# A change to a kernel

A Trainium2 kernel in Tile. Each change is traced through the code before it is run; then its result is given, and at the end why.

## The inputs

The reference program's inputs, by name, type and shape:

~~~text
x: float32 [3125, 256]
src: int32 [53125]
dst: int32 [53125]
edge_weight: float32 [53125]
L0_gnn_W0: float32 [128, 256]
L0_gnn_b0: float32 [128]
L0_gnn_W1: float32 [128, 128]
L0_gnn_b1: float32 [128]
L0_mix_wq: float32 [256, 256]
L0_mix_wk: float32 [256, 256]
L0_mix_wv: float32 [256, 256]
L0_mix_wo: float32 [256, 256]
L0_mix_bo: float32 [256]
L0_mix_ln_k_g: float32 [64]
L0_mix_ln_k_b: float32 [64]
L0_mix_ln_v_g: float32 [64]
L0_mix_ln_v_b: float32 [64]
L0_ffn_gate_w: float32 [256, 8]
L0_ffn_gate_b: float32 [8]
L0_ffn_w1: float32 [8, 256, 1024]
L0_ffn_b1: float32 [8, 1024]
L0_ffn_w2: float32 [8, 1024, 256]
L0_ffn_b2: float32 [8, 256]
~~~

## The kernel

This version passes the check below. Parts that the changes do not touch are left out, as marked.

~~~python
from contextlib import ExitStack
import concourse.bass as bass
import concourse.tile as tile
from concourse import mybir
from concourse.masks import make_identity
from concourse._compat import with_exitstack
FP = mybir.dt.float32
BF = mybir.dt.bfloat16
I32 = mybir.dt.int32
AF = mybir.ActivationFunctionType
ALU = mybir.AluOpType
AX = mybir.AxisListType
PSUM = bass.MemoryType.PSUM
P = 128
N = 3125
D = 256
HD = 128
NE = 53125
NT = 25
NP = NT * P
LAST = N - (NT - 1) * P
SW = 512
STRIPS = [(0, 4), (4, 4), (8, 4), (12, 4), (16, 4), (20, 3), (23, 2)]
EL = 125
EK = NE // EL
EW = 5
NWIN = EK // EW
DUMP = NP * NP
GR = 5
NG = N // GR
GC = 125
NC = NG // GC
SLOT = 128
CA = NP // P
GP = GR * CA
GB = 16
NEXP = 8
CAP = 489
CT = [(j * P, min(P, CAP - j * P)) for j in range((CAP + P - 1) // P)]
F = 1024
FC = F // P
XROWS = NEXP * CAP
FAR = 1 << 20
XW = 2 * D + 2
EPS = 1e-5
FMAX = 3.4028234663852886e38
def rows_all(ap, offset, n):
    return bass.AP(tensor=ap.tensor, offset=ap.offset + offset, ap=[[0, P], [1, n]])
@with_exitstack
def gps_layer(ctx: ExitStack, tc: tile.TileContext, a: dict, out: bass.AP):
    nc = tc.nc
    adj = nc.dram_tensor("adj", [NP * NP + EW * P, 1], FP, kind="Internal").ap()
    keys = nc.dram_tensor("keys", [NE], FP, kind="Internal").ap()
    xbuf = nc.dram_tensor("xbuf", [XROWS, XW], FP, kind="Internal").ap()
    adj_rows = adj[0 : NP * NP].rearrange("(c r) one -> c (r one)", r=NP)
    const = ctx.enter_context(tc.tile_pool(name="const", bufs=1))
    keep = ctx.enter_context(tc.tile_pool(name="keep", bufs=1))
    small = ctx.enter_context(tc.tile_pool(name="small", bufs=3))
    ps_acc = ctx.enter_context(tc.tile_pool(name="ps_acc", bufs=4, space=PSUM))
    ps_mm = ctx.enter_context(tc.tile_pool(name="ps_mm", bufs=2, space=PSUM))
    def acc():
        return ps_acc.tile([P, SW], FP, tag="acc", name="acc")
    mm_pools = [ps_mm]
    def mm():
        mm_pools.append(mm_pools.pop(0))
        return mm_pools[-1].tile([P, SW], FP, tag="mm", name="mm")
    ident = const.tile([P, P], FP)
    make_identity(nc, ident)
    eps_t = const.tile([P, 1], FP)
    nc.vector.memset(eps_t, EPS)
    xa = keep.tile([P, NT, D], FP, tag="xa", name="xa")
    xn = keep.tile([P, NT, D], FP, tag="xn", name="xn")
    def load_tiles(dst, src, t0, t1):
        full = min(t1, NT - 1)
        if full > t0:
            nc.scalar.dma_start(
                dst[:, t0:full, :], src[t0 * P : full * P, :].rearrange("(t p) d -> p t d", p=P)
            )
        if t1 == NT:
            nc.scalar.dma_start(dst[:LAST, NT - 1, :], src[(NT - 1) * P : N, :])
    def inv_sqrt(dst, var, nt):
        v = small.tile([P, 4], FP, tag="nv", name="nv")[:, :nt]
        h = small.tile([P, 4], I32, tag="nh", name="nh")[:, :nt]
        t = small.tile([P, 4], FP, tag="nt", name="nt")[:, :nt]
        nc.vector.tensor_scalar(v, var, EPS, None, op0=ALU.add)
        nc.vector.tensor_scalar(h, v.bitcast(I32), 1, None, op0=ALU.arith_shift_right)
        nc.vector.tensor_scalar(
            dst.bitcast(I32), h, -1.0, float(0x5F3759DF), op0=ALU.mult, op1=ALU.add
        )
        for _ in range(3):
            nc.vector.scalar_tensor_tensor(t, dst, -0.5, dst, op0=ALU.mult, op1=ALU.mult)
            nc.vector.tensor_tensor(t, t, v, ALU.mult)
            nc.vector.scalar_tensor_tensor(dst, t, 1.5, dst, op0=ALU.add, op1=ALU.mult)
    def layer_norm(dst, src, nt):
        mv = small.tile([P, 4, 2], FP, tag="mv", name="mv")
        for j in range(nt):
            st = small.tile([P, 6], FP, tag="st", name="st")
            nc.vector.bn_stats(st, src[:, j, :])
            nc.vector.bn_aggr(mv[:, j, :], st)
        rs = small.tile([P, 4], FP, tag="rs", name="rs")
        nc.scalar.activation(rs[:, :nt], mv[:, :nt, 1], AF.Sqrt, bias=eps_t, scale=1.0)
        nc.vector.reciprocal(rs[:, :nt], rs[:, :nt])
        for j in range(nt):
# ... lines 104 to 106 left out
            )
    def transposed(dst, src, nt):
        for d in range(2):
            pt = mm()
            for j in range(nt):
                nc.tensor.transpose(
                    pt[:, j * P : (j + 1) * P], src[:, j, d * P : (d + 1) * P], ident
                )
            nc.scalar.copy(dst[:, d, : nt * P], pt[:, : nt * P])
    def softmax(dst, src, nt, w):
        mx = small.tile([P, 4], FP, tag="mx", name="mx")
# ... lines 118 to 122 left out
        sm = small.tile([P, 4], FP, tag="sm", name="sm")
# ... lines 124 to 128 left out
    def general():
        with ExitStack() as ph:
            build = ph.enter_context(tc.tile_pool(name="g_build", bufs=1))
            wide = ph.enter_context(tc.tile_pool(name="g_wide", bufs=4))
            junk = ph.enter_context(tc.tile_pool(name="g_junk", bufs=2))
            win = ph.enter_context(tc.tile_pool(name="g_win", bufs=4))
            zero = build.tile([P, NP], FP)
            nc.vector.memset(zero, 0.0)
            def key_of(dst, t_src, t_dst):
                ri = build.tile([EL, EK], I32, tag="ri", name="ri")
                ci = build.tile([EL, EK], I32, tag="ci", name="ci")
                nc.sync.dma_start(ri, t_src)
                nc.sync.dma_start(ci, t_dst)
                rf = build.tile([EL, EK], FP, tag="rf", name="rf")
                cf = build.tile([EL, EK], FP, tag="cf", name="cf")
                nc.vector.tensor_copy(rf, ri)
                nc.vector.tensor_copy(cf, ci)
                nc.vector.scalar_tensor_tensor(
                    dst, cf, float(NP), rf, op0=ALU.mult, op1=ALU.add
                )
            key_f = build.tile([EL, EK], FP)
            key_of(key_f, a["src"], a["dst"])
            nc.sync.dma_start(keys.rearrange("(p k) -> p k", k=EK), key_f)
            key_c = build.tile([EL, EK], FP)
            key_of(key_c, a["src_c"], a["dst_c"])
            di = build.tile([EL, EK], I32)
# ... lines 155 to 158 left out
            to_dump = build.tile([EL, EK], FP)
            nc.vector.tensor_copy(to_dump, di)
            nc.vector.tensor_sub(to_dump, to_dump, key_c)
            ei = build.tile([EL, EW * EL], I32)
            nc.gpsimd.iota(ei, pattern=[[1, EW * EL]], base=0, channel_multiplier=-1)
            later = build.tile([EL, EW * EL], BF)
            nc.vector.tensor_scalar(later, ei, 0.0, None, op0=ALU.is_gt)
            sums = build.tile([EL, EK], FP)
            idx = build.tile([EL, EK], I32)
# ... lines 168 to 172 left out
            def window(w):
                kb = wide.tile([P, EW * EL], FP, tag="kb", name="kb")
                vb = wide.tile([P, EW * EL], FP, tag="vb", name="vb")
                nc.sync.dma_start(kb, rows_all(keys, w * EW * EL, EW * EL))
                nc.sync.dma_start(vb, rows_all(a["edge_weight"], w * EW * EL, EW * EL))
                seen = win.tile([EL, EW], FP, tag="seen", name="seen")
                for j in range(EW):
# ... lines 180 to 182 left out
                    jk = junk.tile([EL, EW * EL], FP, tag="jk", name="jk")
# ... lines 184 to 188 left out
                    jb = junk.tile([EL, EW * EL], BF, tag="jb", name="jb")
# ... lines 190 to 214 left out
    g_pool = att_scope.enter_context(tc.tile_pool(name="g_pool", bufs=1, side="right"))
    att = att_scope.enter_context(tc.tile_pool(name="att", bufs=1, side="right"))
    g = g_pool.tile([P, NT, HD], FP)
    xnT = att.tile([P, 2, NP], FP)
    w_kv = att.tile([P, 2, 2 * D], FP)
    w_q = att.tile([P, 2, D], FP)
    w_o = att.tile([P, 2, D], FP)
    ln_g = att.tile([P, 8, 64], FP)
    ln_b = att.tile([P, 8, 64], FP)
    b_o = att.tile([P, D], FP)
    kvT = att.tile([P, 2, P], FP)
    kvo = att.tile([P, 2, D], FP)
    w_mix = att.tile([P, 2, D], FP)
    with ExitStack() as ph:
        build = ph.enter_context(tc.tile_pool(name="build", bufs=1))
        early = ExitStack()
        find = early.enter_context(tc.tile_pool(name="find", bufs=1))
        prep = early.enter_context(tc.tile_pool(name="prep", bufs=NC))
        tab_i = find.tile([EL, EK + 1], I32)
        tab = find.tile([EL, EK + 2], FP)
# ... lines 235 to 240 left out
        fi = find.tile([P, 1], I32)
        nc.gpsimd.iota(fi, pattern=[[0, 1]], base=0, channel_multiplier=EK)
        ti = find.tile([P, NG], I32)
        nc.gpsimd.iota(ti, pattern=[[GR, NG]], base=0, channel_multiplier=0)
        gi = find.tile([P, NC], I32)
        nc.gpsimd.iota(gi, pattern=[[GR * GC, NC]], base=0, channel_multiplier=GR)
        si = find.tile([P, P], I32)
        nc.gpsimd.iota(si, pattern=[[1, P]], base=0, channel_multiplier=0)
        thr = find.tile([P, NG], FP)
        nc.vector.tensor_copy(thr, ti)
        g_thr = build.tile([P, NC], FP)
        nc.vector.tensor_copy(g_thr, gi)
        steps_f = build.tile([P, P], FP)
        nc.vector.tensor_copy(steps_f, si)
        ones_f = find.tile([P, EK], FP)
# ... lines 256 to 259 left out
        part = find.tile([EL, NG], FP)
# ... lines 261 to 264 left out
        start = find.tile([GC, NC], FP)
        lt = find.tile([GC, EK], FP)
        first = find.tile([GC, NC], FP)
# ... lines 268 to 277 left out
        some = find.tile([GC, NC], FP)
# ... lines 279 to 284 left out
        start_i = find.tile([GC, NC], I32)
# ... lines 286 to 289 left out
        weights = a["edge_weight"].rearrange("(e one) -> e one", one=1)
        edge = build.tile([P, 4, NG], FP)
        matched = find.tile([GC, NC], FP)
        runs = []
        for c in range(NC):
            q = prep.tile([GC, 4, SLOT], FP, tag="q", name="q")
            ends = prep.tile([GC, 2, SLOT], I32, tag="ends", name="ends")
# ... lines 297 to 311 left out
        for c, (q, ends) in enumerate(runs):
            cut = prep.tile([GC, 2, SLOT], I32, tag="cut", name="cut")
# ... lines 314 to 324 left out
            hit = prep.tile([GC, SLOT], FP, tag="hit", name="hit")
# ... lines 326 to 339 left out
        total = mm()
        nc.tensor.matmul(total[:1, :NC], ones_f[:GC, 0:1], matched, start=True, stop=True)
        found = find.tile([1, 1], FP)
        nc.vector.tensor_reduce(found, total[:1, :NC], AX.X, ALU.add)
        found_i = keep.tile([1, 1], I32, tag="found", name="found")
        nc.vector.tensor_copy(found_i, found)
        early.close()
        ps_b = ph.enter_context(tc.tile_pool(name="ps_b", bufs=2, space=PSUM))
        sel = ph.enter_context(tc.tile_pool(name="sel", bufs=3))
        stage = ph.enter_context(tc.tile_pool(name="stage", bufs=2))
        def batch(g0):
            ng = min(GB, NG - g0)
            row, blk, cell, val = (edge[:, i, g0 : g0 + ng, None] for i in range(4))
            in_row = sel.tile([P, GB, GR], FP, tag="in_row", name="in_row")[:, :ng]
# ... lines 354 to 358 left out
            in_blk = sel.tile([P, GB, CA], FP, tag="in_blk", name="in_blk")[:, :ng]
# ... lines 360 to 363 left out
            lhs = sel.tile([P, GB, GR, CA], FP, tag="lhs", name="lhs")[:, :ng]
            nc.vector.tensor_tensor(
                lhs, in_row[:, :, :, None].to_broadcast([P, ng, GR, CA]),
                in_blk[:, :, None, :].to_broadcast([P, ng, GR, CA]), ALU.mult,
            )
            rhs = sel.tile([P, GB, P], FP, tag="rhs", name="rhs")[:, :ng]
# ... lines 370 to 373 left out
            st = stage.tile([P, GB, P], FP, tag="st", name="st_rows")
            for j0 in range(0, ng, 4):
                nj = min(4, ng - j0)
                k = g0 // 4 + j0 // 4
                p = ps_b.tile([P, SW], FP, tag="b", name="b") if k % 3 == 2 else acc()
                for j in range(nj):
                    nc.tensor.matmul(
                        p[:GP, j * P : (j + 1) * P], lhs[:, j0 + j], rhs[:, j0 + j],
                        start=True, stop=True,
                    )
                nc.scalar.copy(
                    st[:GP, j0 : j0 + nj, :],
                    p[:GP, : nj * P].rearrange("p (g b) -> p g b", b=P),
                )
            rows = adj[g0 * GP * P : (g0 + ng) * GP * P, :].rearrange(
                "(g p b) one -> p g (b one)", p=GP, b=P
            )
            nc.sync.dma_start(rows[:112], st[:112, :ng, :])
            nc.sync.dma_start(rows[112:GP], st[112:GP, :ng, :])
        nc.scalar.dma_start(w_kv, a["wkv"].rearrange("(c p) n -> p c n", p=P))
        nc.scalar.dma_start(w_q, a["wq"].rearrange("(c p) n -> p c n", p=P))
        nc.scalar.dma_start(w_o, a["woT"].rearrange("(c p) n -> p c n", p=P))
        nc.scalar.dma_start(b_o, rows_all(a["bo"], 0, D))
        for i, (gain, bias) in enumerate((("ln_k_g", "ln_k_b"), ("ln_v_g", "ln_v_b"))):
            for dst, name in ((ln_g, gain), (ln_b, bias)):
                v = a[name]
                nc.scalar.dma_start(
                    dst[:, 4 * i : 4 * i + 4, :],
                    bass.AP(tensor=v.tensor, offset=v.offset, ap=[[0, P], [0, 4], [1, 64]]),
                )
        nc.vector.memset(kvT, 0.0)
        for w in range(0, NG, GB):
            batch(w)
    found_v = nc.values_load(found_i[0:1, 0:1], min_val=0, max_val=NE)
    with tc.If(found_v < NE):
        general()
    w0T = const.tile([P, 2, HD], FP)
    nc.sync.dma_start(w0T, a["w0T"].rearrange("(c p) n -> p c n", p=P))
    w1T = const.tile([P, HD], FP)
    nc.sync.dma_start(w1T, a["w1T"])
    b0 = const.tile([P, 1], FP)
    nc.sync.dma_start(b0, a["b0"].rearrange("(p one) -> p one", one=1))
    b1 = const.tile([P, HD], FP)
    nc.sync.dma_start(b1, rows_all(a["b1"], 0, HD))
    gate_w = const.tile([P, 2, NEXP], FP)
    nc.sync.dma_start(gate_w, a["gate_w"].rearrange("(c p) n -> p c n", p=P))
    gate_b = const.tile([P, NEXP], FP)
    nc.sync.dma_start(gate_b, rows_all(a["gate_b"], 0, NEXP))
    f_b1 = const.tile([P, NEXP, FC], FP)
    nc.sync.dma_start(f_b1, a["f_b1"].rearrange("p (e f) -> p e f", f=FC))
    ones = const.tile([P, P], FP)
    nc.vector.memset(ones, 1.0)
    gate_c = const.tile([P, 2, NEXP], FP)
    pm = mm()
    for d in range(2):
        nc.tensor.matmul(pm[:, :NEXP], ones, gate_w[:, d, :], start=(d == 0), stop=(d == 1))
    nc.vector.scalar_tensor_tensor(
        gate_c, pm[:, None, :NEXP].to_broadcast([P, 2, NEXP]), -1.0 / D, gate_w,
        op0=ALU.mult, op1=ALU.add,
    )
    ri = const.tile([P, P], I32)
    nc.gpsimd.iota(ri, pattern=[[1, P]], base=0, channel_multiplier=-1)
    upto = const.tile([P, P], FP)
    nc.vector.tensor_scalar(upto, ri, 0.0, None, op0=ALU.is_ge)
    pi = const.tile([P, NEXP], I32)
    nc.gpsimd.iota(pi, pattern=[[-1, NEXP]], base=NEXP, channel_multiplier=0)
    rev = const.tile([P, NEXP], FP)
    nc.vector.tensor_copy(rev, pi)
    qi = const.tile([1, NEXP], I32)
    nc.gpsimd.iota(qi, pattern=[[CAP, NEXP]], base=-1, channel_multiplier=0)
    run = const.tile([P, NEXP], FP)
    nc.vector.memset(run, 0.0)
    nc.vector.tensor_copy(run[:1, :], qi)
    tok = const.tile([P, NT], I32)
    nc.gpsimd.iota(tok, pattern=[[P, NT]], base=0, channel_multiplier=1)
    s_idx = const.tile([P, NT], I32)
    gnn = ctx.enter_context(ExitStack())
    hold = gnn.enter_context(tc.tile_pool(name="hold", bufs=1))
    apool = gnn.enter_context(tc.tile_pool(name="apool", bufs=4))
    zpool = gnn.enter_context(tc.tile_pool(name="zpool", bufs=2))
    kvp = att_scope.enter_context(tc.tile_pool(name="kvp", bufs=2, side="right"))
    hT = hold.tile([P, 2, NP], FP)
    nc.vector.memset(hT[:, :, N:], 0.0)
    empty = hold.tile([P, XW], FP)
    nc.vector.memset(empty, 0.0)
    nc.vector.memset(empty[:, 2 * D + 1 : 2 * D + 2].bitcast(I32), NP)
    n = NEXP * CAP // P
    nc.gpsimd.dma_start(
        xbuf[: n * P, :].rearrange("(p t) d -> p t d", p=P),
        empty[:, None, :].to_broadcast([P, n, XW]),
    )
    nc.gpsimd.dma_start(xbuf[n * P :, :], empty[: NEXP * CAP - n * P, :])
    CH = 5
    def spmm(s, stationary, n, between=lambda i: None):
        t0, nt = STRIPS[s]
        c0, w = t0 * P, min(nt * P, N - t0 * P)
        ps = [acc() for _ in range(n)]
        for q in range(NT // CH):
            at = apool.tile([P, CH, SW], FP, tag="at", name="at")
            r0, full = q * CH * P, min(CH, (N - q * CH * P) // P)
            nc.sync.dma_start(
                at[:, :full, :w],
                adj_rows[r0 : r0 + full * P, c0 : c0 + w].rearrange("(c p) r -> p c r", p=P),
            )
            if full < CH:
                nc.sync.dma_start(at[:LAST, full, :w], adj_rows[r0 + full * P : N, c0 : c0 + w])
            for i in range(CH):
                c = q * CH + i
                k = P if c < NT - 1 else LAST
                for d in range(n):
                    nc.tensor.matmul(
                        ps[d][:, :w], stationary(c, d)[:k], at[:k, i, :w],
                        start=(c == 0), stop=(c == NT - 1),
                    )
            between(s * (NT // CH) + q)
        return ps
    ps_kv = att_scope.enter_context(tc.tile_pool(name="ps_kv", bufs=1, space=PSUM))
    pk = [ps_kv.tile([P, P], FP, tag=f"kv{hp}", name=f"pk{hp}") for hp in range(2)]
    def kv_tile(t):
        pkv = mm()
        for d in range(2):
            nc.tensor.matmul(
                pkv, xnT[:, d, t * P : (t + 1) * P], w_kv[:, d, :],
                start=(d == 0), stop=(d == 1),
            )
        p3 = pkv.rearrange("p (h d) -> p h d", d=64)
        mean = small.tile([P, 8], FP, tag="kmean", name="kmean")
        nc.vector.tensor_reduce(mean, p3, AX.X, ALU.add)
        nc.vector.tensor_scalar_mul(mean, mean, 1.0 / 64.0)
        kv = kvp.tile([P, 8, 64], FP, tag="kv", name="kv")
# ... lines 504 to 506 left out
        sq = kvp.tile([P, 8, 64], FP, tag="sq", name="sq")
        nc.scalar.activation(sq, kv, AF.Square, scale=0.125)
        rs = small.tile([P, 8], FP, tag="krs", name="krs")
        nc.vector.tensor_reduce(rs, sq, AX.X, ALU.add)
        nc.scalar.activation(rs, rs, AF.Sqrt, bias=eps_t, scale=1.0)
# ... lines 512 to 516 left out
        for hp in range(2):
# ... lines 518 to 520 left out
            )
    def mix_weights():
        for hp in range(2):
            for s in range(2):
# ... lines 525 to 530 left out
        for i in range(2):
# ... lines 532 to 537 left out
            nc.vector.tensor_copy(w_mix[:, i, :], p[:, :D])
    def mix_tiles(t0, nt):
        p = mm()
        for j in range(nt):
# ... lines 542 to 556 left out
    steps += [lambda t=t: mix_tiles(t, min(2, NT - t)) for t in range(0, NT, 2)]
    def beside(i):
        if i < len(steps) and steps[i]:
            steps[i]()
    for s, (t0, nt) in enumerate(STRIPS):
        c0, w = t0 * P, min(nt * P, N - t0 * P)
        ps = spmm(s, lambda c, d: xn[:, c, d * P : (d + 1) * P], 2, beside)
        nc.vector.tensor_copy(hT[:, 0, c0 : c0 + w], ps[0][:, :w])
        nc.scalar.copy(hT[:, 1, c0 : c0 + w], ps[1][:, :w])
        pg = mm()
        for j in range(nt):
            for d in range(2):
                nc.tensor.matmul(
                    pg[:, j * HD : (j + 1) * HD],
                    hT[:, d, c0 + j * P : c0 + (j + 1) * P], w0T[:, d, :],
                    start=(d == 0), stop=(d == 1),
                )
        nc.vector.tensor_copy(
            g[:, t0 : t0 + nt, :], pg[:, : nt * HD].rearrange("p (t d) -> p t d", d=HD)
        )
    late = keep.tile([P, NT, D], FP, tag="xn", name="late")
    s0, h_hi = late[:, :, :HD], late[:, :, HD:]
    def padded(p, t0, nt, func, **how):
        w = min(nt * P, N - t0 * P)
        zT = zpool.tile([P, SW], FP, tag="zT", name="zT")
        if w < nt * P:
            nc.vector.memset(zT[:, w : nt * P], 0.0)
        nc.scalar.activation(zT[:, :w], p[:, :w], func, **how)
        return zT
    for s, (t0, nt) in enumerate(STRIPS):
        (p,) = spmm(s, lambda c, d: g[:, c, :], 1, lambda i: beside(i + len(STRIPS) * NT // CH))
        zT = padded(p, t0, nt, AF.Identity, bias=b0, scale=1.0)
        pz = mm()
        for j in range(nt):
            nc.tensor.transpose(
                pz[:, j * P : (j + 1) * P], zT[:, j * P : (j + 1) * P], ident
            )
        softmax(
            s0[:, t0 : t0 + nt, :], pz[:, : nt * P].rearrange("p (t d) -> p t d", d=HD), nt, HD
        )
        lo = zpool.tile([P, 4, HD], FP, tag="lo", name="lo")
        for j in range(0, nt, 2):
            m = min(2, nt - j)
            t = t0 + j
            pt = mm()
            for i in range(m):
                for d in range(2):
                    nc.tensor.transpose(
                        pt[:, i * D + d * P : i * D + (d + 1) * P],
                        hT[:, d, (t + i) * P : (t + i + 1) * P], ident,
                    )
            h3 = pt[:, : m * D].rearrange("p (t d) -> p t d", d=D)
            nc.scalar.copy(h_hi[:, t : t + m, :], h3[:, :, HD:])
            nc.vector.tensor_tensor(
                lo[:, j : j + m, :], h3[:, :, :HD], s0[:, t : t + m, :], ALU.add
            )
        nc.scalar.activation(lo[:, :nt, :], lo[:, :nt, :], AF.Tanh)
        x = xa[:, t0 : t0 + nt, :HD]
        nc.vector.tensor_tensor(x, x, lo[:, :nt, :], ALU.add)
    att_scope.close()
    mm_pools.append(ctx.enter_context(tc.tile_pool(name="ps_m2", bufs=2, space=PSUM)))
    wts = ctx.enter_context(tc.tile_pool(name="wts", bufs=2, side="right"))
    def expert_weights(e):
        w1 = wts.tile([P, 2, F], FP, tag="w1", name="w1")
        nc.scalar.dma_start(w1, a["f_w1"][e].rearrange("(c p) f -> p c f", p=P))
        w2 = wts.tile([P, FC, D], FP, tag="w2", name="w2")
        nc.scalar.dma_start(w2, a["f_w2"][e].rearrange("(c p) d -> p c d", p=P))
        b2 = wts.tile([P, D], FP, tag="b2", name="b2")
        nc.scalar.dma_start(b2, rows_all(a["f_b2"], e * D, D))
        return w1, w2, b2
    ahead = [expert_weights(e) for e in range(2)]
    strip = gnn.enter_context(tc.tile_pool(name="strip", bufs=2))
    rpool = gnn.enter_context(tc.tile_pool(name="rpool", bufs=3))
    for s, (t0, nt) in enumerate(STRIPS):
        tiles = slice(t0, t0 + nt)
        def st(tag):
            return small.tile([P, 4, NEXP], FP, tag=tag, name=tag)[:, :nt, :]
        def st1(tag):
            return small.tile([P, 4], FP, tag=tag, name=tag)[:, :nt]
        def wide_(v):
            return v[:, :, None].to_broadcast([P, nt, NEXP])
        rows = rpool.tile([P, 4, XW], FP, tag="rows", name="rows")[:, :nt, :]
        x = rows[:, :, D : 2 * D]
        nc.scalar.copy(x[:, :, :HD], xa[:, tiles, :HD])
        nc.gpsimd.tensor_copy(rows[:, :, 2 * D + 1].bitcast(I32), tok[:, tiles])
        stats = small.tile([P, 4, 2, 6], FP, tag="stats", name="stats")
        for j in range(nt):
            nc.vector.bn_stats(stats[:, j, 0, :], x[:, j, :HD])
        (p,) = spmm(s, lambda c, d: s0[:, c, :], 1)
        zT = padded(p, t0, nt, AF.Copy)
        pz = mm()
        for j in range(nt):
            nc.tensor.matmul(
                pz[:, j * HD : (j + 1) * HD], zT[:, j * P : (j + 1) * P], w1T,
                start=True, stop=True,
            )
        s1 = strip.tile([P, 4, HD], FP, tag="s1", name="s1")[:, :nt, :]
        nc.vector.tensor_tensor(
            s1, pz[:, : nt * HD].rearrange("p (t d) -> p t d", d=HD),
            b1[:, None, :].to_broadcast([P, nt, HD]), ALU.add,
        )
        mx = st1("mx1")
        nc.vector.tensor_reduce(mx, s1, AX.X, ALU.max, negate=True)
        sm = st1("sm1")
        for j in range(nt):
            nc.scalar.activation(
                s1[:, j, :], s1[:, j, :], AF.Exp, bias=mx[:, j : j + 1], scale=1.0,
                accum_out=sm[:, j : j + 1],
            )
        nc.vector.reciprocal(sm, sm)
        for j in range(nt):
            nc.vector.scalar_tensor_tensor(
                s1[:, j, :], s1[:, j, :], sm[:, j : j + 1], h_hi[:, t0 + j, :],
                op0=ALU.mult, op1=ALU.add,
            )
        nc.scalar.activation(s1, s1, AF.Tanh)
        nc.vector.tensor_tensor(x[:, :, HD:], xa[:, tiles, HD:], s1, ALU.add)
        xT = strip.tile([P, 2, SW], FP, tag="xT", name="xT")
        transposed(xT, x, nt)
        pg = mm()
        for j in range(nt):
            for d in range(2):
                nc.tensor.matmul(
                    pg[:, j * NEXP : (j + 1) * NEXP], xT[:, d, j * P : (j + 1) * P],
                    gate_c[:, d, :], start=(d == 0), stop=(d == 1),
                )
        mv = small.tile([P, 4, 2], FP, tag="mv", name="mv")[:, :nt, :]
        for j in range(nt):
            nc.vector.bn_stats(stats[:, j, 1, :], x[:, j, HD:])
            nc.vector.bn_aggr(mv[:, j, :], stats[:, j, :, :])
        rs = st1("rs2")
        inv_sqrt(rs, mv[:, :, 1], nt)
        logit = st("logit")
        nc.vector.tensor_tensor(
            logit, pg[:, : nt * NEXP].rearrange("p (t e) -> p t e", e=NEXP), wide_(rs), ALU.mult
        )
        nc.vector.tensor_tensor(
            logit, logit, gate_b[:, None, :].to_broadcast([P, nt, NEXP]), ALU.add
        )
        top = st1("top")
        nc.vector.tensor_reduce(top, logit, AX.X, ALU.max)
        oh = st("oh")
        nc.vector.tensor_tensor(oh, logit, wide_(top), ALU.is_ge)
        nc.vector.tensor_tensor(oh, oh, rev[:, None, :].to_broadcast([P, nt, NEXP]), ALU.mult)
        first = st1("first")
        nc.vector.tensor_reduce(first, oh, AX.X, ALU.max)
        nc.vector.tensor_tensor(oh, oh, wide_(first), ALU.is_equal)
        pp = mm()[:, : nt * NEXP]
        p3 = pp.rearrange("p (t e) -> p t e", e=NEXP)
        nc.tensor.matmul(
            pp, ones, run[:, None, :].to_broadcast([P, nt, NEXP]), start=True, stop=False
        )
        for j in range(nt - 1):
            nc.tensor.matmul(
                p3[:, j + 1 :, :], ones,
                oh[:, j : j + 1, :].to_broadcast([P, nt - 1 - j, NEXP]), start=False, stop=False,
            )
        nc.tensor.matmul(pp, upto, oh, start=False, stop=True)
        nmr = st1("nmr")
        nc.vector.scalar_tensor_tensor(
            nmr, mv[:, :, 0], -1.0, rs, op0=ALU.mult, op1=ALU.mult
        )
        for j in range(nt):
            nc.scalar.activation(
                rows[:, j, :D], x[:, j, :], AF.Identity, bias=nmr[:, j : j + 1],
                scale=rs[:, j : j + 1],
            )
        nc.vector.tensor_tensor(logit, logit, wide_(top), ALU.subtract)
        nc.scalar.activation(logit, logit, AF.Exp)
        end = st1("end")
        nc.vector.tensor_scalar(
            end, first, -float(CAP), float((NEXP + 1) * CAP), op0=ALU.mult, op1=ALU.add
        )
        took = st("took")
        nc.vector.tensor_tensor(took, oh, p3, ALU.mult)
        row = st1("row")
        nc.vector.tensor_reduce(row, took, AX.X, ALU.add)
        nc.vector.tensor_tensor(end, row, end, ALU.is_ge)
        nc.vector.scalar_tensor_tensor(
            s_idx[:, tiles], end, float(FAR), row, op0=ALU.mult, op1=ALU.add
        )
        sm = st1("sm2")
        nc.vector.tensor_reduce(sm, logit, AX.X, ALU.add)
        nc.vector.reciprocal(rows[:, :, 2 * D], sm)
        for j in range(nt):
            nc.vector.tensor_tensor(run, run, oh[:, j, :], ALU.add)
        for j in range(nt):
            t = t0 + j
            n = P if t < NT - 1 else LAST
            sc = nc.gpsimd.indirect_dma_start(
                out=xbuf,
                out_offset=bass.IndirectOffsetOnAxis(ap=s_idx[:n, t : t + 1], axis=0),
                in_=rows[:n, j, :],
                in_offset=None,
                bounds_check=XROWS - 1,
                oob_is_err=False,
            )
            tc.declare_no_dep(sc.ins, group="slots", reason="tokens have rows of their own")
            tc.add_to_no_dep_group("slots", sc.ins)
        full = min(nt, NT - 1 - t0)
        nc.sync.dma_start(
            out[t0 * P : (t0 + full) * P, :].rearrange("(t p) d -> p t d", p=P), x[:, :full, :]
        )
        if full < nt:
            nc.sync.dma_start(out[(t0 + full) * P : N, :], x[:LAST, full, :])
    gnn.close()
    with ExitStack() as ph:
        ffn = ph.enter_context(tc.tile_pool(name="ffn", bufs=2))
        fin = ph.enter_context(tc.tile_pool(name="fin", bufs=3))
        fc1 = ph.enter_context(tc.tile_pool(name="fc1", bufs=1))
        lim = fc1.tile([P, 3], FP)
        nc.vector.memset(lim[:, 0:1], 1e4)
        nc.vector.memset(lim[:, 1:2], -1e4)
        nc.vector.memset(lim[:, 2:3], 0.0)
        for e in range(NEXP):
            w1, w2, b2 = ahead[e] if e < 2 else expert_weights(e)
            r0, r1 = e * CAP, (e + 1) * CAP
            rw = r0 + CT[-1][0]
            xe = ffn.tile([P, 4, XW], FP, tag="xe", name="xe")
            nc.sync.dma_start(xe[:, :3, :], xbuf[r0:rw, :].rearrange("(t p) d -> p t d", p=P))
            nc.sync.dma_start(xe[: CT[-1][1], 3, :], xbuf[rw:r1, :])
            xeT = ffn.tile([P, 2, CAP], FP, tag="xeT", name="xeT")
            for d in range(2):
                pt = mm()
                for j, (c0, n) in enumerate(CT):
                    nc.tensor.transpose(
                        pt[:, c0 : c0 + n], xe[:n, j, d * P : (d + 1) * P], ident[:n, :n]
                    )
                nc.scalar.copy(xeT[:, d, :], pt[:, :CAP])
            hm = ffn.tile([P, FC, CAP], FP, tag="hm", name="hm")
            for f in range(FC):
                p = acc()
                for d in range(2):
                    nc.tensor.matmul(
                        p[:, :CAP], w1[:, d, f * P : (f + 1) * P], xeT[:, d, :],
                        start=(d == 0), stop=(d == 1),
                    )
                nc.scalar.activation(
                    hm[:, f, :], p[:, :CAP], AF.Relu, bias=f_b1[:, e, f : f + 1], scale=1.0
                )
            for j, (c0, n) in enumerate(CT):
                p = mm()
                for f in range(FC):
                    nc.tensor.matmul(
                        p[:n, :D], hm[:, f, c0 : c0 + n], w2[:, f, :],
                        start=(f == 0), stop=(f == FC - 1),
                    )
                y = fin.tile([P, D], FP, tag="y", name="y")[:n]
                nc.vector.tensor_tensor(y, p[:n, :D], b2[:n], ALU.add)
                nc.scalar.activation(y, y, AF.Copy, scale=xe[:n, j, 2 * D : 2 * D + 1])
                for i in range(3):
                    mk = fin.tile([P, D], I32, tag="mk", name="mk")[:n]
                    if i == 0:
                        nc.vector.tensor_scalar(mk, y, FMAX, None, op0=ALU.is_gt)
                    elif i == 1:
                        nc.vector.tensor_scalar(mk, y, -FMAX, None, op0=ALU.is_lt)
                    else:
                        nc.vector.tensor_tensor(mk, y, y, ALU.not_equal)
                    nc.vector.copy_predicated(y, mk, lim[:n, i : i + 1].to_broadcast([n, D]))
                nc.vector.tensor_tensor(y, y, xe[:n, j, D : 2 * D], ALU.add)
                sc = nc.gpsimd.indirect_dma_start(
                    out=out,
                    out_offset=bass.IndirectOffsetOnAxis(
                        ap=xe[:n, j, 2 * D + 1 : 2 * D + 2].bitcast(I32), axis=0
                    ),
                    in_=y,
                    in_offset=None,
                    bounds_check=N - 1,
                    oob_is_err=False,
                )
                tc.declare_no_dep(sc.ins, group="out", reason="tokens have rows of their own")
                tc.add_to_no_dep_group("out", sc.ins)
def kernel(**inputs):
    import numpy as np
    import concourse.bacc as bacc
    from concourse.bass_utils import run_bass_kernel_spmd
    v = {k: np.asarray(x) for k, x in inputs.items()}
    by_column = lambda x: x.reshape(EK, EL).T
    laid = {
        "x": v["x"],
        "src": v["src"].reshape(EL, EK),
        "dst": v["dst"].reshape(EL, EK),
        "src_c": by_column(v["src"]),
        "dst_c": by_column(v["dst"]),
        "edge_weight": v["edge_weight"],
        "w0T": v["L0_gnn_W0"].T,
        "b0": v["L0_gnn_b0"],
        "w1T": v["L0_gnn_W1"].T,
        "b1": v["L0_gnn_b1"],
        "wq": v["L0_mix_wq"],
        "wkv": np.concatenate([v["L0_mix_wk"].T, v["L0_mix_wv"].T], axis=1),
        "woT": v["L0_mix_wo"].T,
        "bo": v["L0_mix_bo"],
        "ln_k_g": v["L0_mix_ln_k_g"],
        "ln_k_b": v["L0_mix_ln_k_b"],
        "ln_v_g": v["L0_mix_ln_v_g"],
        "ln_v_b": v["L0_mix_ln_v_b"],
        "gate_w": v["L0_ffn_gate_w"],
        "gate_b": v["L0_ffn_gate_b"],
        "f_w1": v["L0_ffn_w1"],
        "f_b1": v["L0_ffn_b1"].reshape(NEXP, FC, P).transpose(2, 0, 1).reshape(P, NEXP * FC),
        "f_w2": v["L0_ffn_w2"],
        "f_b2": v["L0_ffn_b2"].reshape(NEXP * D),
    }
    nc = bacc.Bacc("TRN2", target_bir_lowering=False, num_devices=1)
    arrays, args = {}, {}
    for name, x in laid.items():
        x = np.ascontiguousarray(x)
        arrays[f"in_{name}"] = x
        args[name] = nc.dram_tensor(
            f"in_{name}", x.shape, mybir.dt.from_np(x.dtype), kind="ExternalInput"
        ).ap()
    out = nc.dram_tensor("out_0", (N, D), FP, kind="ExternalOutput").ap()
    with tile.TileContext(nc) as tc:
        gps_layer(tc, args, out)
    r = run_bass_kernel_spmd(nc, [arrays], core_ids=[0])
    return r.results[0]["out_0"]
~~~

## The check

Each version is built for the chip and then run in the instruction-level simulator with its race detector on. The run must end, and the outputs must be finite and agree with the reference within bounds. A version can fail by a data race, a semaphore race, a deadlock, NaN or inf, wrong values, a read of memory that it has not written, or a refusal by the build. The simulator fills memory that was never written with NaN and refuses most reads of bytes that still belong to an earlier tile. Tile gives a tile its slot at its first write; tiles of one tag take their slots in the order in which the code first writes them, while other ready work may be reordered; a deadlock over slots is found when the kernel is built.

## Change 1, to the kernel above

~~~diff
--- before.py
+++ after.py
@@ -36,7 +36,8 @@
 GB = 16
 NEXP = 8
 CAP = 489
-CT = [(j * P, min(P, CAP - j * P)) for j in range((CAP + P - 1) // P)]
+HALF = 2 * P
+BIG = 4
 F = 1024
 FC = F // P
 XROWS = NEXP * CAP
@@ -419,8 +420,6 @@
     nc.sync.dma_start(gate_w, a["gate_w"].rearrange("(c p) n -> p c n", p=P))
     gate_b = const.tile([P, NEXP], FP)
     nc.sync.dma_start(gate_b, rows_all(a["gate_b"], 0, NEXP))
-    f_b1 = const.tile([P, NEXP, FC], FP)
-    nc.sync.dma_start(f_b1, a["f_b1"].rearrange("p (e f) -> p e f", f=FC))
     ones = const.tile([P, P], FP)
     nc.vector.memset(ones, 1.0)
     gate_c = const.tile([P, 2, NEXP], FP)
@@ -447,6 +446,12 @@
     tok = const.tile([P, NT], I32)
     nc.gpsimd.iota(tok, pattern=[[P, NT]], base=0, channel_multiplier=1)
     s_idx = const.tile([P, NT], I32)
+    ki = const.tile([1, NEXP], I32)
+    nc.gpsimd.iota(
+        ki, pattern=[[-8 * CAP - 1, NEXP]], base=8 + NEXP - 1, channel_multiplier=0
+    )
+    key_base = const.tile([1, NEXP], FP)
+    nc.vector.tensor_copy(key_base, ki)
     gnn = ctx.enter_context(ExitStack())
     hold = gnn.enter_context(tc.tile_pool(name="hold", bufs=1))
     apool = gnn.enter_context(tc.tile_pool(name="apool", bufs=4))
@@ -615,16 +620,23 @@
         nc.vector.tensor_tensor(x, x, lo[:, :nt, :], ALU.add)
     att_scope.close()
     mm_pools.append(ctx.enter_context(tc.tile_pool(name="ps_m2", bufs=2, space=PSUM)))
-    wts = ctx.enter_context(tc.tile_pool(name="wts", bufs=2, side="right"))
-    def expert_weights(e):
+    wts_0 = ctx.enter_context(tc.tile_pool(name="wts_0", bufs=1, side="right"))
+    f_w1 = a["f_w1"].rearrange("e (c p) f -> p e c f", p=P)
+    f_w2 = a["f_w2"].rearrange("e (c p) d -> p e c d", p=P)
+    f_b2 = a["f_b2"].rearrange("(e d) -> e d", d=D)
+    f_b1 = a["f_b1"].rearrange("p (e f) -> p e f", f=FC)
+    def expert_weights(wts, e):
+        one = bass.ds(e, 1)
         w1 = wts.tile([P, 2, F], FP, tag="w1", name="w1")
-        nc.scalar.dma_start(w1, a["f_w1"][e].rearrange("(c p) f -> p c f", p=P))
+        nc.scalar.dma_start(w1[:, None], f_w1[:, one])
         w2 = wts.tile([P, FC, D], FP, tag="w2", name="w2")
-        nc.scalar.dma_start(w2, a["f_w2"][e].rearrange("(c p) d -> p c d", p=P))
-        b2 = wts.tile([P, D], FP, tag="b2", name="b2")
-        nc.scalar.dma_start(b2, rows_all(a["f_b2"], e * D, D))
-        return w1, w2, b2
-    ahead = [expert_weights(e) for e in range(2)]
+        nc.scalar.dma_start(w2[:, None], f_w2[:, one])
+        b1_e = wts.tile([P, FC], FP, tag="b1_e", name="b1_e")
+        nc.scalar.dma_start(b1_e[:, None], f_b1[:, one])
+        b2_e = wts.tile([P, D], FP, tag="b2_e", name="b2_e")
+        nc.scalar.dma_start(b2_e[:, None], f_b2[one, :].partition_broadcast(P))
+        return w1, w2, b1_e, b2_e
+    ahead = expert_weights(wts_0, 0)
     strip = gnn.enter_context(tc.tile_pool(name="strip", bufs=2))
     rpool = gnn.enter_context(tc.tile_pool(name="rpool", bufs=3))
     for s, (t0, nt) in enumerate(STRIPS):
@@ -635,34 +647,34 @@
             return small.tile([P, 4], FP, tag=tag, name=tag)[:, :nt]
         def wide_(v):
             return v[:, :, None].to_broadcast([P, nt, NEXP])
+        stats = small.tile([P, 4, 2, 6], FP, tag="stats", name="stats")
+        for j in range(nt):
+            nc.vector.bn_stats(stats[:, j, 0, :], xa[:, t0 + j, :HD])
+        (p,) = spmm(s, lambda c, d: s0[:, c, :], 1)
+        zT = padded(p, t0, nt, AF.Copy)
+        pz = mm()
+        for j in range(nt):
+            nc.tensor.matmul(
+                pz[:, j * HD : (j + 1) * HD], zT[:, j * P : (j + 1) * P], w1T,
+                start=True, stop=True,
+            )
+        s1 = strip.tile([P, 4, HD], FP, tag="s1", name="s1")[:, :nt, :]
+        nc.vector.tensor_tensor(
+            s1, pz[:, : nt * HD].rearrange("p (t d) -> p t d", d=HD),
+            b1[:, None, :].to_broadcast([P, nt, HD]), ALU.add,
+        )
+        mx = st1("mx1")
+        nc.vector.tensor_reduce(mx, s1, AX.X, ALU.max, negate=True)
+        sm = st1("sm1")
+        for j in range(nt):
+            nc.scalar.activation(
+                s1[:, j, :], s1[:, j, :], AF.Exp, bias=mx[:, j : j + 1], scale=1.0,
+                accum_out=sm[:, j : j + 1],
+            )
         rows = rpool.tile([P, 4, XW], FP, tag="rows", name="rows")[:, :nt, :]
         x = rows[:, :, D : 2 * D]
         nc.scalar.copy(x[:, :, :HD], xa[:, tiles, :HD])
         nc.gpsimd.tensor_copy(rows[:, :, 2 * D + 1].bitcast(I32), tok[:, tiles])
-        stats = small.tile([P, 4, 2, 6], FP, tag="stats", name="stats")
-        for j in range(nt):
-            nc.vector.bn_stats(stats[:, j, 0, :], x[:, j, :HD])
-        (p,) = spmm(s, lambda c, d: s0[:, c, :], 1)
-        zT = padded(p, t0, nt, AF.Copy)
-        pz = mm()
-        for j in range(nt):
-            nc.tensor.matmul(
-                pz[:, j * HD : (j + 1) * HD], zT[:, j * P : (j + 1) * P], w1T,
-                start=True, stop=True,
-            )
-        s1 = strip.tile([P, 4, HD], FP, tag="s1", name="s1")[:, :nt, :]
-        nc.vector.tensor_tensor(
-            s1, pz[:, : nt * HD].rearrange("p (t d) -> p t d", d=HD),
-            b1[:, None, :].to_broadcast([P, nt, HD]), ALU.add,
-        )
-        mx = st1("mx1")
-        nc.vector.tensor_reduce(mx, s1, AX.X, ALU.max, negate=True)
-        sm = st1("sm1")
-        for j in range(nt):
-            nc.scalar.activation(
-                s1[:, j, :], s1[:, j, :], AF.Exp, bias=mx[:, j : j + 1], scale=1.0,
-                accum_out=sm[:, j : j + 1],
-            )
         nc.vector.reciprocal(sm, sm)
         for j in range(nt):
             nc.vector.scalar_tensor_tensor(
@@ -761,48 +773,79 @@
             nc.sync.dma_start(out[(t0 + full) * P : N, :], x[:LAST, full, :])
     gnn.close()
     with ExitStack() as ph:
-        ffn = ph.enter_context(tc.tile_pool(name="ffn", bufs=2))
+        wts = ph.enter_context(tc.tile_pool(name="wts", bufs=3))
+        ffn = ph.enter_context(tc.tile_pool(name="ffn", bufs=3))
         fin = ph.enter_context(tc.tile_pool(name="fin", bufs=3))
         fc1 = ph.enter_context(tc.tile_pool(name="fc1", bufs=1))
         lim = fc1.tile([P, 3], FP)
         nc.vector.memset(lim[:, 0:1], 1e4)
         nc.vector.memset(lim[:, 1:2], -1e4)
         nc.vector.memset(lim[:, 2:3], 0.0)
-        for e in range(NEXP):
-            w1, w2, b2 = ahead[e] if e < 2 else expert_weights(e)
-            r0, r1 = e * CAP, (e + 1) * CAP
-            rw = r0 + CT[-1][0]
-            xe = ffn.tile([P, 4, XW], FP, tag="xe", name="xe")
-            nc.sync.dma_start(xe[:, :3, :], xbuf[r0:rw, :].rearrange("(t p) d -> p t d", p=P))
-            nc.sync.dma_start(xe[: CT[-1][1], 3, :], xbuf[rw:r1, :])
-            xeT = ffn.tile([P, 2, CAP], FP, tag="xeT", name="xeT")
+        total = mm()
+        nc.tensor.matmul(total[:, :NEXP], ones, run, start=True, stop=True)
+        order = fc1.tile([1, NEXP], FP)
+        nc.vector.scalar_tensor_tensor(
+            order, total[:1, :NEXP], 8.0, key_base, op0=ALU.mult, op1=ALU.add
+        )
+        nc.vector.max(order, order)
+        key_i = fc1.tile([1, NEXP], I32)
+        nc.vector.tensor_copy(key_i, order)
+        id_i = fc1.tile([1, NEXP], I32)
+        nc.vector.tensor_scalar(id_i, key_i, NEXP - 1, None, op0=ALU.bitwise_and)
+        nc.vector.tensor_scalar(id_i, id_i, -1.0, float(NEXP - 1), op0=ALU.mult, op1=ALU.add)
+        few = fc1.tile([1, 1], I32)
+        nc.vector.tensor_scalar(
+            few, key_i[:, BIG : BIG + 1], float(8 * HALF + 8), None, op0=ALU.is_lt
+        )
+        def tokens(row, slots, pool=ffn):
+            xe = pool.tile([P, 2, XW], FP, tag="xe", name="xe")
+            n = slots // P
+            nc.sync.dma_start(
+                xe[:, :n, :], xbuf[bass.ds(row, n * P), :].rearrange("(t p) d -> p t d", p=P)
+            )
+            if n * P < slots:
+                nc.sync.dma_start(
+                    xe[: slots - n * P, n, :], xbuf[bass.ds(row + n * P, slots - n * P), :]
+                )
+            return xe
+        def turned(xe, slots):
+            tiles = [(c, min(P, slots - c)) for c in range(0, slots, P)]
+            xeT = ffn.tile([P, 2, HALF], FP, tag="xeT", name="xeT")
+            pt = mm()
             for d in range(2):
-                pt = mm()
-                for j, (c0, n) in enumerate(CT):
+                for j, (c, n) in enumerate(tiles):
                     nc.tensor.transpose(
-                        pt[:, c0 : c0 + n], xe[:n, j, d * P : (d + 1) * P], ident[:n, :n]
+                        pt[:, d * HALF + c : d * HALF + c + n],
+                        xe[:n, j, d * P : (d + 1) * P], ident[:n, :n],
                     )
-                nc.scalar.copy(xeT[:, d, :], pt[:, :CAP])
-            hm = ffn.tile([P, FC, CAP], FP, tag="hm", name="hm")
+            nc.scalar.copy(
+                xeT[:, :, :slots], pt.rearrange("p (d s) -> p d s", d=2)[:, :, :slots]
+            )
+            return xeT
+        def inner(xeT, w1, b1_e, slots):
+            hm = ffn.tile([P, FC, HALF], FP, tag="hm", name="hm")
             for f in range(FC):
                 p = acc()
                 for d in range(2):
                     nc.tensor.matmul(
-                        p[:, :CAP], w1[:, d, f * P : (f + 1) * P], xeT[:, d, :],
+                        p[:, :slots], w1[:, d, f * P : (f + 1) * P], xeT[:, d, :slots],
                         start=(d == 0), stop=(d == 1),
                     )
                 nc.scalar.activation(
-                    hm[:, f, :], p[:, :CAP], AF.Relu, bias=f_b1[:, e, f : f + 1], scale=1.0
-                )
-            for j, (c0, n) in enumerate(CT):
+                    hm[:, f, :slots], p[:, :slots], AF.Relu, bias=b1_e[:, f : f + 1], scale=1.0
+                )
+            return hm
+        def outer(hm, xe, w2, b2_e, slots):
+            for j, c in enumerate(range(0, slots, P)):
+                n = min(P, slots - c)
                 p = mm()
                 for f in range(FC):
                     nc.tensor.matmul(
-                        p[:n, :D], hm[:, f, c0 : c0 + n], w2[:, f, :],
+                        p[:n, :D], hm[:, f, c : c + n], w2[:, f, :],
                         start=(f == 0), stop=(f == FC - 1),
                     )
                 y = fin.tile([P, D], FP, tag="y", name="y")[:n]
-                nc.vector.tensor_tensor(y, p[:n, :D], b2[:n], ALU.add)
+                nc.vector.tensor_tensor(y, p[:n, :D], b2_e[:n], ALU.add)
                 nc.scalar.activation(y, y, AF.Copy, scale=xe[:n, j, 2 * D : 2 * D + 1])
                 for i in range(3):
                     mk = fin.tile([P, D], I32, tag="mk", name="mk")[:n]
@@ -826,6 +869,43 @@
                 )
                 tc.declare_no_dep(sc.ins, group="out", reason="tokens have rows of their own")
                 tc.add_to_no_dep_group("out", sc.ins)
+        def work(halves):
+            held = []
+            for weights, xe, slots in halves:
+                w1, w2, b1_e, b2_e = weights
+                xeT = turned(xe, slots)
+                if held:
+                    outer(*held)
+                held = [inner(xeT, w1, b1_e, slots), xe, w2, b2_e, slots]
+            outer(*held)
+        gate = tokens(0, HALF, fc1)
+        row_i = fc1.tile([1, NEXP], I32)
+        behind = fc1.tile([1, NEXP], FP)
+        nc.vector.tensor_scalar(
+            behind, gate[:1, 0, :NEXP], 0.0, 0.0, op0=ALU.is_lt, op1=ALU.mult
+        )
+        nc.vector.scalar_tensor_tensor(
+            behind, id_i, float(CAP), behind, op0=ALU.mult, op1=ALU.add
+        )
+        nc.vector.tensor_scalar(row_i, behind, float(HALF), None, op0=ALU.add)
+        def second(r):
+            e = nc.scalar.value_load(id_i[0:1, r : r + 1], min_val=0, max_val=NEXP - 1)
+            row = nc.sync.value_load(
+                row_i[0:1, r : r + 1], min_val=HALF, max_val=HALF + (NEXP - 1) * CAP
+            )
+            return expert_weights(wts, e), tokens(row, CAP - HALF), CAP - HALF
+        few_v = nc.values_load(few[0:1, 0:1], min_val=0, max_val=1)
+        with tc.If(few_v < 1):
+            work(second(r) for r in range(BIG, NEXP))
+        def halves():
+            for e in range(NEXP):
+                yield (
+                    expert_weights(wts, e) if e else ahead,
+                    gate if e == 0 else tokens(e * CAP, HALF), HALF,
+                )
+            for r in range(BIG):
+                yield second(r)
+        work(halves())
 def kernel(**inputs):
     import numpy as np
     import concourse.bacc as bacc
~~~

### Trace

1. Hunks in order.
- Constants: `CT` goes; `HALF = 256`, `BIG = 4` come.
- The `const` tile `f_b1` and its DMA go.
- New `ki` (iota) and `key_base`, [1, 8].
- `wts` (bufs=2) becomes `wts_0` (bufs=1); `expert_weights(wts, e)` slices by `bass.ds`, adds tags `b1_e`, `b2_e`; `ahead` holds expert 0 only.
- Strip loop: `bn_stats` reads `xa`; the `rows` tile and its two fills move below the Exp.
- FFN: pools `wts` and `ffn` with bufs=3; `total`, `order`, `key_i`, `id_i`, `few`; helpers `tokens`, `turned`, `inner`, `outer`, `work`.
- Tail: `gate`, `behind`, `row_i`, `second` with register offsets, a `tc.If`, then `halves()`.

2. Strip reorder. `x[:, :, :HD]` was a copy of `xa[:, tiles, :HD]`, and `bn_stats` now reads `xa[:, t0 + j, :HD]`, the same values, last written in the second strip loop. The first read of `x` is `transposed(xT, x, nt)`, which is after the moved copy. `rows[:, :, 2 * D + 1]` is read only by the scatter. Closed. The first fill of `xa` is among lines left out.

3. Counts. `run` row 0 starts at `e*CAP - 1`, the other rows at 0, and every strip adds `oh`. So `ones.T @ run` gives `e*489 - 1 + cnt_e`. `ki[e] = 15 - (8*489 + 1)*e`. The key is `8*(489e - 1 + cnt) + 15 - 3912e - e = 8*cnt + 7 - e`. For e=0, cnt=400: 3207. For e=7, cnt=300: 2400. The largest intermediate is under 8*(3423+3200), exact in fp32. `key & 7 = 7 - e`, and `-1*(7-e) + 7 = e`. The keys differ modulo 8, so the ids form a permutation.

4. Does `cnt` include padding? `run += oh[:, j, :]` runs on all 128 partitions of tile 24, 75 rows beyond `LAST = 53`. Finite `oh` rows there inflate a count, which at worst runs more second halves. Slots of real tokens are unaffected: `upto` counts only earlier partitions, and tile 24 is the last. `oh` comes out of `is_equal`, so it is 0 or 1. For the count, a padding row whose logits were NaN would give `is_ge` zeros, `first = 0` and all ones, again an overcount. `total` stays finite.

5. `nc.vector.max(order, order)`. The Trainium skill's "VectorE: DVE Perf Modes" names `Max8` as an op with eight comparators. The code relies on a descending list of eight from eight inputs. The Trainium skill does not say whether this op may write over its input. All eight inputs must be seen before the largest is known, so the in-place form is sound by its data flow. A builder objection remains a small open risk.

6. Integer operands. `bitwise_and` has I32 in and out with the immediate 7, the same form as `arith_shift_right` with `1` in `inv_sqrt`. `id_i * -1.0 + 7` and `is_lt` into I32 use values below 2^24, which convert exactly. `total[:1, :NEXP]` is the only PSUM input of its instruction, and `key_base` starts at partition 0.

7. Threshold. `few = key[4] < 2056`. With cnt = 256 the key is at most 2055, so few=1. With cnt = 257 it is at least 2056, so few=0. When few=1, ranks 4 to 7 hold at most 256 tokens, in slots 0..255, all inside the first half. When few=0, the If body covers ranks 4..7. Ranks 0..3 always get `second(r)`. Every occupied slot is processed exactly once.

8. Rows. First halves read `e*489 .. e*489+255`; for e=7 that is 3423..3678. `row_i = id*489 + 256`, because `behind` starts as `(..is_lt 0.0) * 0.0 = 0`. Its input `gate[:1, 0, :8]` is written by the DMA in `tokens(0, HALF, fc1)`. Second halves have slots = 233 and n = 1: rows `row..row+127`, then 105 rows into `xe[:105, 1]`. For id=7: row = 3679, last row 3679+232 = 3911 = XROWS-1. `max_val = 256 + 3423 = 3679` agrees. All of `xbuf` was filled from `empty`, whose token index `NP` fails `bounds_check=N - 1`.

9. Are the register-offset reads of `xbuf` ordered after the scatters? The scatters drop dependencies only among group "slots". `gate` is a static read of `xbuf`, ordered after the scatters, whose `out=xbuf` spans the whole tensor. The chain `gate → behind → row_i → nc.sync.value_load → dma_start` puts every dynamic read behind them through data. Nothing writes `xbuf` later. `e` is loaded on scalar and used by scalar DMAs; `row` is loaded on sync and used by sync DMAs. The weight tensors are inputs that are never written.

10. Shapes and PSUM. In `turned`, slots=256 fills columns 0..255 (d=0) and 256..511 (d=1), one bank. For slots=233: 0..127, 128..232, 256..383, 384..488, and the copy reads `[:, :, :233]` of each half, exactly the written columns. Each transpose is a single write and nothing accumulates onto it. `inner` reads `xeT[:, d, :233]` and writes `hm[:, f, :233]`. `outer` reads `hm[:, f, 128:233]` and `xe[:105, 1]`. Each eight-matmul group has its own `mm()` tile with `start` on f=0. Bank use is unchanged at 4+2+2 = 8.

11. Slots. The code order in `work` is load(i), turned(i), outer(i-1), inner(i). At most two of `w1`, `w2`, `xe`, `hm` are live, against bufs=3. Load 4 needs the slot of load 1, which is released by outer(1), issued during trip 2. The If body allocates and releases all its own `wts`, `ffn`, `fin` and PSUM tiles. Only `gate`, `ahead`, `lim`, `id_i`, `row_i` and `ident` cross it, in bufs=1 pools with their own tags. No cycle appears.

12. SBUF in the FFN phase, bytes per partition. `xa` and `late`: 2 × 25600 = 51200. One weight set: 8192+8192+32+1024 = 17440, and four sets make 69760. `ffn`: (4112+2048+8192) × 3 = 43056. `gate` 4112, `fin` 6144, `const` about 5000, `small` a few thousand. The total is near 183,000 bytes (179 KiB). The Trainium skill's "SBUF — State Buffer" gives about 208 KiB usable, so the margin is about 29 KiB. During the strips the right side shrinks from two weight sets to one.

13. Writes to `out`. The strip stores of `x` precede the FFN scatters as tracked accesses, since the no-dependency group holds only scatters. Scatters inside and outside the If touch distinct token rows, because each token holds one slot. The If block is scheduled as one unit before `halves()`.

14. Weighing. No step found a certain fault. The arithmetic, bounds, slots and space all close. The remaining risks are refusals over the new forms (in-place `max`, register-offset broadcast DMA for `b2_e`, `value_load` inside the If), then a race report around the If. The riskiest new access is the dynamic read `xbuf[bass.ds(row, n * P), :]`, closed by `behind` reading `gate[:1, 0, :NEXP]`. The forecast is a pass, with a build refusal as the likeliest alternative.

Verdict before the run: it passes the check (chance of passing: 72 in 100).

### Result

The version passed the check. It also gave the right result on a Trainium2 chip.

## Why change 1 passed

A near version deadlocked:

~~~text
DeadlockException: Deadlock detected!
Tile w1_8478 (needed by I-8459, BassTileConditionalBlock from kernel.py::897) is waiting for a slot of tag 'w1' (without tag= or offset=, a tile's tag is its name) of pool 'wts' (bufs=2); all of that tag's slots are held by w1_7256, w1_7264.
If the tiles on a line above must be live at the same time, raise bufs= for their tag or give some of them another tag.
  line 949, in kernel: with tile.TileContext(nc) as tc:
~~~

From that version to this one (the hunks that bear on the fault; 2 others are left out):

~~~diff
--- before.py
+++ after.py
@@ -621,10 +621,10 @@
     att_scope.close()
     mm_pools.append(ctx.enter_context(tc.tile_pool(name="ps_m2", bufs=2, space=PSUM)))
-    wts = ctx.enter_context(tc.tile_pool(name="wts", bufs=2, side="right"))
+    wts_0 = ctx.enter_context(tc.tile_pool(name="wts_0", bufs=1, side="right"))
     f_w1 = a["f_w1"].rearrange("e (c p) f -> p e c f", p=P)
     f_w2 = a["f_w2"].rearrange("e (c p) d -> p e c d", p=P)
     f_b2 = a["f_b2"].rearrange("(e d) -> e d", d=D)
     f_b1 = a["f_b1"].rearrange("p (e f) -> p e f", f=FC)
-    def expert_weights(e):
+    def expert_weights(wts, e):
         one = bass.ds(e, 1)
         w1 = wts.tile([P, 2, F], FP, tag="w1", name="w1")
@@ -637,5 +637,5 @@
         nc.scalar.dma_start(b2_e[:, None], f_b2[one, :].partition_broadcast(P))
         return w1, w2, b1_e, b2_e
-    ahead = [expert_weights(e) for e in range(2)]
+    ahead = expert_weights(wts_0, 0)
     strip = gnn.enter_context(tc.tile_pool(name="strip", bufs=2))
     rpool = gnn.enter_context(tc.tile_pool(name="rpool", bufs=3))
@@ -774,4 +774,5 @@
     gnn.close()
     with ExitStack() as ph:
+        wts = ph.enter_context(tc.tile_pool(name="wts", bufs=3))
         ffn = ph.enter_context(tc.tile_pool(name="ffn", bufs=3))
         fin = ph.enter_context(tc.tile_pool(name="fin", bufs=3))
@@ -893,5 +894,5 @@
                 row_i[0:1, r : r + 1], min_val=HALF, max_val=HALF + (NEXP - 1) * CAP
             )
-            return expert_weights(e), tokens(row, CAP - HALF), CAP - HALF
+            return expert_weights(wts, e), tokens(row, CAP - HALF), CAP - HALF
         few_v = nc.values_load(few[0:1, 0:1], min_val=0, max_val=1)
         with tc.If(few_v < 1):
@@ -900,5 +901,5 @@
             for e in range(NEXP):
                 yield (
-                    ahead[e] if e < len(ahead) else expert_weights(e),
+                    expert_weights(wts, e) if e else ahead,
                     gate if e == 0 else tokens(e * CAP, HALF), HALF,
                 )
~~~

The easiest place to break was slot lifetime across `with tc.If(few_v < 1):`. The body calls `second(r)`, which needs fresh `w1`, `w2`, `b1_e` and `b2_e` tiles, while the prefetched `ahead` stays live until `work(halves())`, written after the block.

The rule comes from the check: tiles of one tag are first written in code order. The readers of `ahead` need `xeT` and `hm` tiles that queue behind those of the If body, so `ahead` cannot free a slot for that body.

In the near version `ahead = [expert_weights(e) for e in range(2)]` filled both slots of `wts` (bufs=2). The message shows `w1_8478`, needed by the conditional block `I-8459`, waiting on slots held by `w1_7256` and `w1_7264`, the two prefetched sets, since they are the only `w1` tiles that the printed code writes before the block. The build found this, so no program existed.

Here `ahead = expert_weights(wts_0, 0)` has its own bufs=1 pool, and `expert_weights(wts, e)` draws on a bufs=3 pool that is empty when the block starts. In code order `work` has at most two `w2` tiles live, since load i precedes `outer` of i-1, and three slots cover that.

The original kernel had the same two-set prefetch, but there expert 2's load follows expert 0's readers in code, with no block between.

The trace in hindsight. The forecast was right. Step 11 decided it: `ahead` crosses the If in a bufs=1 pool, and the body takes and frees its own `wts` tiles. Step 14 ranked the dynamic `xbuf` read as riskiest; the near run points at these slots instead.

Step 4 is false in "`upto` counts only earlier partitions": `is_ge` on the iota includes the token's own partition, which `base=-1` of `qi` offsets. Its conclusion stands.

Step 2 left the first fill of `xa` to omitted lines, step 5 guessed at `max`, and step 6 leaned on `inv_sqrt`. The build accepted the in-place `max`, `bitwise_and`, the broadcast DMA and `value_load` in the If. No message shows whether the If body executed.

To carry over. When a change puts a `tc.If` between a prefetch and its readers, list the tiles live across the block and check, per pool and tag, whether they hold slots of a tag on which the body draws.
